# A change to a kernel

A Trainium2 kernel in Tile for eight cores. Each change is traced through the code before it is run; then its result is given, and at the end why.

## The inputs

From the reference program:

~~~python
kernel_name = 'mk_adj_resnorm_d4_adj_r2_817e0f'
~~~

The reference program's inputs, by name, type and shape, before any split over the cores:

~~~text
x: bfloat16 [2048, 256]
adj: bfloat16 [2048, 2048]
L0_gnn_W: bfloat16 [4, 64, 64]
L0_gnn_V: bfloat16 [4, 2, 64, 1]
L0_gnn_enc_bn_gamma: bfloat16 [256]
L0_gnn_enc_bn_beta: bfloat16 [256]
L0_gnn_enc_mlp_W: bfloat16 [256, 256]
L0_gnn_enc_mlp_b: bfloat16 [256]
L0_gnn_enc_mlp_bn_gamma: bfloat16 [256]
L0_gnn_enc_mlp_bn_beta: bfloat16 [256]
L0_gnn_dec_mlp_W: bfloat16 [256, 256]
L0_gnn_dec_mlp_b: bfloat16 [256]
L0_gnn_dec_mlp_bn_gamma: bfloat16 [256]
L0_gnn_dec_mlp_bn_beta: bfloat16 [256]
L1_gnn_W: bfloat16 [256, 256]
L2_gnn_Wq: bfloat16 [256, 256]
L2_gnn_bq: bfloat16 [256]
L2_gnn_Wk: bfloat16 [256, 256]
L2_gnn_bk: bfloat16 [256]
L2_gnn_Wv: bfloat16 [256, 256]
L2_gnn_bv: bfloat16 [256]
L3_gnn_W: bfloat16 [256, 256]
L3_gnn_b: bfloat16 [256]
~~~

## The kernel

This version passes the check below.

~~~python
import concourse.bass as bass
from concourse import mybir
from concourse.kernels.custom_comms.operand import get_peer_info
from concourse.libnrt import ArmIdentity
from concourse.masks import make_identity
CORES = ("core_a", "core_b", "hbm")
AF = mybir.ActivationFunctionType
OP = mybir.AluOpType
AX = mybir.AxisListType
BF = mybir.dt.bfloat16
F32 = mybir.dt.float32
I32 = mybir.dt.int32
ET = mybir.EngineType
EPS_BN = 1e-6
EPS_LN = 1e-5
EPS_DEG = 1e-8
def input_shard_spec():
    return {"x": (CORES, None), "adj": (CORES, None)}
def kernel(tc, ins, outs):
    nc = tc.nc
    groups = [list(range(8))]
    out = outs[0]
    with tc.sbuf_pool(name="sb", bufs=1) as sb:
        def tile(shape, dt, name, tag=None, bufs=1):
            return sb.tile(shape, dt, name=name, tag=tag or name, bufs=bufs)
        recv = {}
        half, quarter = ([128, 8, 256], BF), ([128, 8, 128], BF)
        for name, (shape, dt) in dict(
            f2=([128, 8, 256], BF), xw=([128, 8, 2, 4, 66], BF), st1=([128, 8, 12], F32),
            st2=([128, 8, 12], F32), h00=quarter, h01=quarter, h10=quarter, h11=quarter, st3=([128, 8, 12], F32),
            x100=quarter, x101=quarter, x110=quarter, x111=quarter,
            x2t0=half, x2t1=half, v=([128, 8, 2, 256], BF), x30=half, x31=half, o0=half, o1=half,
        ).items():
            recv[name] = tile(shape, dt, "g_" + name)
        names = list(recv)
        with tc.collective(replica_groups=groups, shared_outs=[t[120:128] if n == "f2" else t[:] for n, t in recv.items()], sems=len(names)) as cc:
            def gather(name, src, pattern="R p f -> S p R f", dst=None):
                sem = cc.sems[names.index(name)]
                dst = recv[name][:] if dst is None else dst
                inc = cc.remote_dma_broadcast_einops(dst, src, remote_sem=sem, repeat=pattern)
                cc.wait_inc(sem, inc, acquire=[dst])
                return recv[name]
            def collect(srcs, dst):
                by_place = {(a.logical, a.pa.rid): a.pa for a in (ArmIdentity(k, n=128) for k in range(128))}
                for arm in tc.SwitchCoreId([ET.Pool, ET.SP], n=128):
                    rank = arm.logical % 8
                    chip = [by_place[arm.logical - rank + r, arm.pa.rid] for r in range(8)]
                    routes = [get_peer_info(pa, chip[0]) for pa in chip]
                    if rank:
                        for name, src in srcs:
                            cc.remote_dma(recv[name][:, rank, :], src, remote_sem=cc.sems[names.index(name)], pid=routes[rank].peer_pid,
                                          routing_id=routes[rank].peer_routing_id, dma_engine_mask=routes[rank].peer_dma_mask)
                    else:
                        for c, (name, src) in enumerate(srcs):
                            nc.sync.dma_start(out=dst[:, c, 0], in_=src)
                            got = recv[name][:, 1:8, :]
                            cc.wait_inc(cc.sems[names.index(name)], sum(bin(p.peer_dma_mask).count("1") for p in routes[1:]), acquire=[got])
                            nc.sync.dma_start(out=dst[:, c, 1:8], in_=got)
            with tc.manual_schedule(engines={ET.PE, ET.DVE, ET.Activation}):
                body(tc, nc, sb, tile, ins, out, gather, recv, collect)
def body(tc, nc, sb, tile, ins, out, gather, recv, collect):
    V, S, PE, G = nc.vector, nc.scalar, nc.tensor, nc.gpsimd
    def ts(out, in0, s1, op0, s2=None, op1=None):
        if op1 is None:
            V.tensor_scalar(out=out, in0=in0, scalar1=s1, scalar2=None, op0=op0)
        else:
            V.tensor_scalar(out=out, in0=in0, scalar1=s1, scalar2=s2, op0=op0, op1=op1)
    def tt(out, a, b, op, eng=None):
        (eng or V).tensor_tensor(out=out, in0=a, in1=b, op=op)
    def stt(out, a, s, b, op0, op1):
        V.scalar_tensor_tensor(out=out, in0=a, scalar=s, in1=b, op0=op0, op1=op1)
    wl = tile([128, 2, 64], BF, "wl")
    nc.scalar.dma_start(out=wl[:], in_=ins["L0_gnn_W"][:, :, :].rearrange("(c h) d e -> (h d) c e", h=2))
    vb = tile([128, 2, 2, 64], BF, "vb")
    for hh, eng in enumerate((nc.sync, nc.scalar)):
        eng.dma_start(out=vb[hh * 64:(hh + 1) * 64].rearrange("p c k e -> p c (k e)"),
                      in_=ins["L0_gnn_V"][:, :, :, :].rearrange("(c t) k d o -> t c (k d o)", t=2)[hh:hh + 1].to_broadcast([64, 2, 128]))
    x = tile([128, 2, 256], BF, "x")
    nc.sync.dma_start(out=x[:], in_=ins["x"][:, :].rearrange("(c p) f -> p c f", p=128))
    adj = tile([128, 2, 2048], BF, "adj")
    for q in range(2):
        nc.sync.dma_start(out=adj[:, :, q * 1024:(q + 1) * 1024], in_=ins["adj"][:, q * 1024:(q + 1) * 1024].rearrange("(c p) j -> p c j", p=128))
    wnames = ["L0_gnn_enc_mlp_W", "L0_gnn_dec_mlp_W", "L1_gnn_W", "L2_gnn_Wq", "L2_gnn_Wk", "L2_gnn_Wv", "L3_gnn_W"]
    vec_names = ["L0_gnn_enc_bn_gamma", "L0_gnn_enc_bn_beta", "L0_gnn_enc_mlp_b", "L0_gnn_enc_mlp_bn_gamma",
                 "L0_gnn_enc_mlp_bn_beta", "L0_gnn_dec_mlp_b", "L0_gnn_dec_mlp_bn_gamma", "L0_gnn_dec_mlp_bn_beta",
                 "L2_gnn_bq"]
    nv = len(vec_names)
    wall = tile([128, len(wnames), 2, 256], BF, "wall")
    wload = {n: wall[:, k] for k, n in enumerate(wnames)}
    vecs = tile([16, 256], BF, "vecs")
    rows = tile([1, 2, 256], BF, "rows")
    ones = tile([128, 128], BF, "ones")
    V.memset(ones[:], 1.0)
    wv = tile([128, 2, 3, 128], BF, "wv")
    V.memset(wv[:], 0.0)
    warm = tile([128, 2], F32, "warm")
    S.activation(warm[:], ones[:, 0:2], AF.Sigmoid)
    ident = tile([128, 128], BF, "ident")
    make_identity(nc, ident[:])
    f2g = recv["f2"]
    G.memset(f2g[0:96], 0.0)
    G.memset(f2g[96:120], 0.0)
    bd = tile([128, 2, 128], BF, "bd")
    V.memset(bd[:], 0.0)
    xwo = tile([128, 2, 4, 66], BF, "xwo")
    V.memset(xwo[:, :, :, 64:66], 1.0)
    identf = tile([128, 8], F32, "identf")
    V.tensor_copy(identf[:], ident[:, 120:128])
    onecol = tile([128, 1], F32, "onecol")
    V.tensor_reduce(out=onecol[:], in_=identf[:, 4:8], axis=AX.X, op=OP.add)
    ident2 = tile([128, 128], BF, "ident2")
    ts(ident2[:], ident[:], 2.0, OP.mult)
    nmean = tile([128, 128], BF, "nmean")
    V.memset(nmean[:], -1.0 / 256.0)
    with tc.psum_pool(name="psA", bufs=1) as ps:
        def ptile(shape, dt, tag, bufs):
            return ps.tile(shape, dt, name=tag, tag=tag, bufs=bufs)
        def small(shape, dt):
            return ptile(shape, dt, "small", 2)
        def preheat(n):
            hz = small([128, 512], F32)
            for k in range(n):
                PE.matmul(hz[:], lhsT=ones[:], rhs=ones[:].unsqueeze(1).to_broadcast([128, 4, 128]), start=True, stop=True)
        preheat(6)
        px = small([128, 2, 2, 128], BF)
        for fc in range(2):
            for c in range(2):
                PE.transpose(px[:, fc, c, :], x[:, c, fc * 128:(fc + 1) * 128], ident[:])
        xt = tile([128, 2, 256], BF, "xt")
        S.copy(xt[:], px[:].rearrange("p a b c -> p a (b c)"))
        preheat(2)
        wvm = tile([128, 2, 2, 64], F32, "wvm")
        wvr = tile([128, 2, 2], F32, "wvr")
        tt(wvm[:], vb[:], wl[:].unsqueeze(2).to_broadcast([128, 2, 2, 64]), OP.mult)
        V.tensor_reduce(out=wvr[:], in_=wvm[:], axis=AX.X, op=OP.add)
        wvf = wv[:].rearrange("p a k b -> p (a k b)")
        for hh in range(2):
            rws = slice(hh * 64, (hh + 1) * 64)
            o = 120 + hh
            V.tensor_copy(wvf[rws, o:o + 387:386], wvr[rws, :, 1])
        for hh in range(2):
            rws = slice(hh * 64, (hh + 1) * 64)
            o = (1 + hh) * 128 + 124 + hh
            V.tensor_copy(wvf[rws, o:o + 387:386], wvr[rws, :, 0])
        p = small([128, 256], F32)
        for c in range(2):
            PE.matmul(p[:], lhsT=wv[:, c, 0, :], rhs=xt[:, c, :], start=(c == 0), stop=(c == 1))
        f2 = tile([128, 256], BF, "f2")
        ts(f2[:], p[:], onecol[:, 0:1], OP.add)
        gather("f2", f2[120:128], dst=f2g[120:128])
        f1 = tile([128, 4, 256], BF, "f1", "f1")
        for c in range(2):
            p = small([128, 2, 256], F32)
            for hh in range(2):
                PE.matmul(p[:, hh, :], lhsT=wv[:, c, 1 + hh, :], rhs=xt[:, c, :], start=True, stop=True)
            if c == 0:
                tt(f1[:, 0:2, :], p[:], identf[:, 0:2].unsqueeze(2).to_broadcast([128, 2, 256]), OP.add)
            else:
                for hh in range(2):
                    S.activation(f1[:, 2 + hh, :], p[:, hh, :], AF.Identity, bias=identf[:, 2 + hh:3 + hh])
        for hh in range(2):
            rws = slice(hh * 64, (hh + 1) * 64)
            V.tensor_copy(bd[rws, :, hh * 64:(hh + 1) * 64], wl[rws, :, :])
        p = small([128, 2, 2, 128], F32)
        for c in range(2):
            for fc in range(2):
                PE.matmul(p[:, c, fc, :], lhsT=xt[:, fc, c * 128:(c + 1) * 128], rhs=bd[:, fc, :], start=True, stop=True)
        S.copy(xwo[:, :, :, 0:64], p[:].rearrange("p c f (h d) -> p c (f h) d", d=64))
        xwg = gather("xw", xwo[:], pattern="R p c h d -> S p R c h d")
        V.memset(wall[:, :, 0, 0:1], 0.0)
        for n in wnames[:2]:
            nc.sync.dma_start(out=wload[n], in_=ins[n][:, :].rearrange("(c p) f -> p c f", p=128))
        for k, n in enumerate(vec_names):
            nc.sync.dma_start(out=vecs[k:k + 1, :], in_=ins[n][:].unsqueeze(0))
        for n in wnames[2:]:
            nc.sync.dma_start(out=wload[n], in_=ins[n][:, :].rearrange("(c p) f -> p c f", p=128))
        for k, n in enumerate(("L2_gnn_bv", "L3_gnn_b")):
            nc.sync.dma_start(out=rows[:, k, :], in_=ins[n][:].unsqueeze(0))
        adjt = tile([128, 16, 256], BF, "adjt")
        def adj_transpose(q, c, copy):
            p = small([128, 4, 128], BF)
            for k in range(4):
                jc = 4 * q + k
                PE.transpose(p[:, k, :], adj[:, c, jc * 128:(jc + 1) * 128], ident[:])
            copy(adjt[:, 4 * q:4 * q + 4, c * 128:(c + 1) * 128], p[:])
        et = [tile([128, 16, 256], BF, "et%d" % h) for h in range(4)]
        edge = tile([128, 16, 256], BF, "edge")
        dg = [tile([128, 2, 128], BF, "dg%d" % h) for h in range(4)]
        nmax = tile([128, 4, 2], BF, "nmax")
        wrow = tile([128, 4, 2], BF, "wrow")
        mxs, zs = {}, {}
        def z_group(g):
            h, q = divmod(g, 4)
            z = ptile([128, 4, 256], F32, "z", 2)
            for k in range(4):
                jc = 4 * q + k
                PE.matmul(z[:, k, :], lhsT=f2g[:, jc // 2, (jc % 2) * 128:(jc % 2 + 1) * 128], rhs=f1[:, h, :], start=True, stop=True)
            S.activation(et[h][:, 4 * q:4 * q + 4, :], z[:], AF.Sigmoid)
        def prod(h, q, eng=None):
            sl = slice(4 * q, 4 * q + 4)
            tt(et[h][:, sl, :], et[h][:, sl, :], adjt[:, sl, :], OP.mult, eng)
        def tree(h, n, eng=None):
            if n == 8:
                mx = mxs[h] = tile([128, 8, 256], BF, "mx%d" % h, "mx", 2)
                tt(mx[:], et[h][:, 0:8, :], et[h][:, 8:16, :], OP.max, eng)
            else:
                mx = mxs[h]
                tt(mx[:, 0:n, :], mx[:, 0:n, :], mx[:, n:2 * n, :], OP.max, eng)
        pmx = {}
        def max_transpose(h):
            p = pmx[h] = small([128, 2, 128], BF)
            for c in range(2):
                PE.transpose(p[:, c, :], mxs[h][:, 0, c * 128:(c + 1) * 128], ident[:])
        def max_diag(h):
            nm = tile([128, 2], F32, "nm%d" % h)
            V.tensor_reduce(out=nm[:], in_=pmx[h][:], axis=AX.X, op=OP.max, negate=True)
            for c in range(2):
                ts(dg[h][:, c, :], ident[:], nm[:, c:c + 1], OP.mult, 0.0, OP.min)
            ts(nmax[:, h, :], nm[:], 0.0, OP.min)
        mbs = {}
        def max_bcast_mm(h):
            mbs[h] = small([128, 256], F32)
            PE.matmul(mbs[h][:], lhsT=ones[:], rhs=dg[h][:].rearrange("p c i -> p (c i)"), start=True, stop=True)
        def max_bcast_copy(h):
            mb = tile([128, 256], BF, "mb%d" % h)
            V.tensor_copy(mb[:], mbs[h][:])
            mbs[h] = mb
        def sub(h, q):
            sl = slice(4 * q, 4 * q + 4)
            tt(et[h][:, sl, :], et[h][:, sl, :], mbs[h][:].unsqueeze(1).to_broadcast([128, 4, 256]), OP.add)
        def exp_sb(h, q):
            S.activation(et[h][:, 8 * q:8 * q + 8, :], et[h][:, 8 * q:8 * q + 8, :], AF.Exp)
        def exp_ps(h, q):
            db = dg[h][:].rearrange("p c i -> p (c i)").unsqueeze(1).to_broadcast([128, 2, 256])
            z = ptile([128, 4, 256], F32, "z", 2)
            for k in range(2):
                jc = 4 * q + 2 * k
                PE.matmul(z[:, 2 * k:2 * k + 2, :], lhsT=ident[:], rhs=et[h][:, jc:jc + 2, :], start=True, stop=False)
                PE.matmul(z[:, 2 * k:2 * k + 2, :], lhsT=ones[:], rhs=db, start=False, stop=True)
            S.activation(et[h][:, 4 * q:4 * q + 4, :], z[:], AF.Exp)
        def exp_one(h, q):
            S.activation(et[h][:, 4 * q:4 * q + 4, :], et[h][:, 4 * q:4 * q + 4, :], AF.Exp)
        acc, nmx, tot = [], [], []
        vsum = tile([128, 4, 66], F32, "vsum")
        nmxs = tile([128, 2, 4, 66], F32, "nmxs")
        def value_sum(qs):
            if 0 in qs:
                tot.append(ptile([128, 4, 66], F32, "acc", 2))
            for jc in qs:
                PE.matmul(tot[0][:], lhsT=ones[:], rhs=xwg[:, jc // 2, jc % 2, :, :].rearrange("p h d -> p (h d)"), start=(jc == 0), stop=(jc == 15))
        def edge_sum(c, qs):
            if 0 in qs:
                nmx.append(ptile([128, 4, 66], F32, "acc", 2))
            for jc in qs:
                PE.matmul(nmx[c][:], lhsT=edge[:, jc, c * 128:(c + 1) * 128],
                          rhs=xwg[:, jc // 2, jc % 2, :, :].rearrange("p h d -> p (h d)"), start=(jc == 0), stop=(jc == 15))
        def nonedge(c):
            tt(nmxs[:, c], vsum[:], nmx[c][:], OP.subtract)
        def att(h, qs=range(4)):
            for q in qs:
                for c in range(2):
                    if len(acc) <= c:
                        acc.append(ptile([128, 4, 66], F32, "acc", 2))
                    for jc in range(4 * q, 4 * q + 4):
                        PE.matmul(acc[c][:, h, 0:65], lhsT=et[h][:, jc, c * 128:(c + 1) * 128],
                                  rhs=xwg[:, jc // 2, jc % 2, h, 0:65], start=(jc == 0), stop=(jc == 15))
        araw = tile([128, 2, 4, 66], F32, "araw")
        def correct(h):
            for c in range(2):
                stt(araw[:, c, h, 0:65], nmxs[:, c, h, 0:65], wrow[:, h, c:c + 1], acc[c][:, h, 0:65], OP.mult, OP.subtract)
        r = tile([128, 2, 4], F32, "r")
        flag = tile([128, 2], F32, "flag")
        xa = tile([128, 2, 4, 64], BF, "xa")
        def finish(h0, h1):
            ts(r[:, :, h0:h1], araw[:, :, h0:h1, 64], -0.5, OP.min)
            V.reciprocal(r[:, :, h0:h1], r[:, :, h0:h1])
            for c in range(2):
                tt(xa[:, c, h0:h1], araw[:, c, h0:h1, 0:64], r[:, c, h0:h1].unsqueeze(2).to_broadcast([128, h1 - h0, 64]), OP.mult)
        def edge_only(h, q, eng=None):
            sl = slice(4 * q, 4 * q + 4)
            tt(et[h][:, sl, :], et[h][:, sl, :], edge[:, sl, :], OP.mult, eng)
        z_group(0)
        z_group(1)
        for k, (q, c) in enumerate((q, c) for q in range(4) for c in range(2)):
            adj_transpose(q, c, V.tensor_copy)
            if k in (2, 4, 6, 7):
                z_group({2: 2, 4: 3, 6: 4, 7: 5}[k])
        prod(0, 0, G)
        for q in range(1, 4):
            prod(0, q)
        for q in range(2):
            prod(1, q, G)
        tree(0, 8)
        tree(0, 4)
        tree(0, 2)
        tree(0, 1)
        ts(edge[:], adjt[:], 0.0, OP.not_equal)
        for g in range(6, 10):
            z_group(g)
            value_sum(range(3 * (g - 6), 3 * (g - 6) + 3))
        max_transpose(0)
        prod(1, 2)
        prod(1, 3)
        max_diag(0)
        z_group(10)
        value_sum(range(12, 16))
        z_group(11)
        z_group(12)
        max_bcast_mm(0)
        tree(1, 8)
        max_bcast_copy(0)
        z_group(13)
        edge_sum(0, range(0, 3))
        z_group(14)
        edge_sum(0, range(3, 6))
        for q in range(4):
            sub(0, q)
        z_group(15)
        tree(1, 4)
        tree(1, 2)
        tree(1, 1)
        for q in range(4):
            prod(2, q, G)
        for q in range(3):
            prod(3, q, G)
        edge_sum(0, range(6, 16))
        max_transpose(1)
        V.tensor_copy(vsum[:], tot[0][:])
        max_diag(1)
        for q in range(2):
            exp_sb(0, q)
        edge_sum(1, range(0, 6))
        exp_ps(1, 0)
        exp_ps(1, 1)
        edge_sum(1, range(6, 16))
        nonedge(0)
        tree(2, 8)
        tree(2, 4)
        tree(2, 2)
        tree(2, 1)
        nonedge(1)
        max_transpose(2)
        max_diag(2)
        exp_ps(1, 2)
        max_bcast_mm(2)
        max_bcast_copy(2)
        sub(2, 2)
        sub(2, 3)
        exp_ps(1, 3)
        exp_ps(2, 0)
        exp_ps(2, 1)
        exp_sb(2, 1)
        prod(3, 3)
        tree3 = mxs[3] = tile([128, 8, 256], BF, "mx3", "mx", 2)
        for k in (1, 0):
            tt(tree3[:, 4 * k:4 * k + 4], et[3][:, 4 * k:4 * k + 4, :], et[3][:, 4 * k + 8:4 * k + 12, :], OP.max)
        tree(3, 4)
        tree(3, 2)
        tree(3, 1)
        att(0)
        for q in range(4):
            edge_only(0, q, G)
        max_transpose(3)
        max_diag(3)
        max_bcast_mm(3)
        exp_ps(3, 0)
        exp_ps(3, 1)
        max_bcast_copy(3)
        sub(3, 2)
        sub(3, 3)
        S.activation(wrow[:], nmax[:], AF.Exp)
        att(1)
        for q in (2, 3):
            exp_one(3, q)
        pd = small([128, 2], F32)
        for c in range(2):
            for jc in range(16):
                PE.matmul(pd[:, c:c + 1], lhsT=adjt[:, jc, c * 128:(c + 1) * 128], rhs=ones[:, 0:1], start=(jc == 0), stop=(jc == 15))
        dd = tile([128, 4], F32, "dd")
        ts(dd[:, 0:2], pd[:], 1.0, OP.add)
        ts(dd[:, 2:4], pd[:], EPS_DEG, OP.add)
        correct(0)
        correct(1)
        finish(0, 2)
        att(2)
        for q in range(4):
            edge_only(2, q, G)
        correct(2)
        att(3)
        correct(3)
        finish(2, 4)
    with tc.psum_pool(name="psB", bufs=1, reuse_waits="tile") as ps:
        def small(shape, dt):
            return ps.tile(shape, dt, name="small", tag="small", bufs=4)
        def big(shape, dt):
            return ps.tile(shape, dt, name="big", tag="big", bufs=2)
        def wtile(shape, dt):
            return ps.tile(shape, dt, name="wt", tag="wt", bufs=1)
        hp = ps.tile([128, 512], F32, name="heat", tag="heat", bufs=1)
        def heat(n, gate=None):
            if gate is not None:
                PE.matmul(hp[0:1, 0:8], lhsT=gate.bitcast(BF)[:, 1:2], rhs=adj[:, 0, 0:8], start=True, stop=True)
            for k in range(n):
                PE.matmul(hp[:], lhsT=ident[:], rhs=adj[:, k % 2, 0:512], start=True, stop=True)
        def transposed(n):
            wt = tile([128, 2, 256], BF, "t_" + n)
            p = big([128, 2, 2, 128], BF)
            for a in range(2):
                for b in range(2):
                    PE.transpose(p[:, b, a, :], wload[n][:, a, b * 128:(b + 1) * 128], ident[:])
            S.copy(wt[:], p[:].rearrange("p a b c -> p a (b c)"))
            return wt
        def to_cols(src):
            res = []
            for fc in range(2):
                p = small([128, 2, 128], BF)
                for c in range(2):
                    PE.transpose(p[:, c, :], src[:, c, fc * 128:(fc + 1) * 128], ident[:])
                res.append(p[:].rearrange("p a b -> p (a b)"))
            return res
        def rsqrt_steps(out, var, eps, fold, name):
            n = out.shape[1]
            t = tile([128, 5, n], F32, name + "_rs")
            v, y, f, u, q = (t[:, k, :] for k in range(5))
            res = [lambda: ts(v, var, eps, OP.add) if isinstance(eps, float) else tt(v, var, eps, OP.add),
                   lambda: ts(y.bitcast(I32), v.bitcast(I32), -0.5, OP.mult, float(0x5F1FFFF9), OP.add)]
            if n > 2:
                res += [lambda: tt(u, y, y, OP.mult), lambda: tt(u, u, v, OP.mult)]
            else:
                res += [lambda k=k: stt(u[:, k:k + 1], y[:, k:k + 1], v[:, k:k + 1], y[:, k:k + 1], OP.mult, OP.mult) for k in range(n)]
            return res + [
                lambda: ts(f, y, 0.66314881, OP.mult) if fold is None else stt(f, y, 0.66314881, fold, OP.mult, OP.mult),
                lambda: stt(q, u, -2.6553948, u, OP.add, OP.mult),
                lambda: stt(out, q, 3.1702573, f, OP.add, OP.mult),
            ]
        def rsqrt(out, var, eps, fold, name):
            for step in rsqrt_steps(out, var, eps, fold, name):
                step()
        p = wtile([128, 2, 16], BF)
        for c in range(2):
            PE.transpose(p[:, c, 0:nv], vecs[0:nv, c * 128:(c + 1) * 128], ident[0:nv, 0:nv])
        vt = tile([128, 2, 16], F32, "vt")
        S.copy(vt[:, :, 0:nv], p[:, :, 0:nv])
        def vec(n):
            return vt[:, :, vec_names.index(n)]
        def bn_send(tag, srcs):
            st = tile([128, 2, 6], F32, "st_" + tag)
            for c in range(2):
                V.bn_stats(st[:, c, :], srcs[c])
            return gather(tag, st[:].rearrange("p a b -> p (a b)"))
        def bn_coef(tag, g, gamma, beta):
            mv = tile([128, 2, 2], F32, "mv_" + tag)
            sc = tile([128, 2], F32, "s_" + tag)
            nmean = tile([128, 2], F32, "nmean_" + tag)
            gv = g[:].rearrange("p r (c k) -> p c r k", c=2)
            for c in range(2):
                V.bn_aggr(mv[:, c, :], gv[:, c])
            if tag == "st3":
                heat(5, mv[:, 1, 1:2])
            steps = rsqrt_steps(sc[:], mv[:, :, 1], EPS_BN, vec(gamma), "bn_" + tag)
            for step in steps[:2]:
                step()
            ts(nmean[:], mv[:, :, 0], -1.0, OP.mult)
            for step in steps[2:]:
                step()
            t = tile([128, 2], F32, "t_" + tag)
            for c in range(2):
                stt(t[:, c:c + 1], nmean[:, c:c + 1], sc[:, c:c + 1], vec(beta)[:, c:c + 1], OP.mult, OP.add)
            return [sc[:, c:c + 1] for c in range(2)], [t[:, c:c + 1] for c in range(2)]
        def affine(dst, src, s, t):
            ts(dst[:, 0, :], src[0], s[0], OP.mult, t[0], OP.add)
            S.activation(dst[:, 1, :], src[1], AF.Identity, bias=t[1], scale=s[1])
        def linear_t(w, src, add=None):
            res = []
            for ec in range(2):
                p = small([128, 256], F32)
                if add is not None:
                    PE.matmul(p[:], lhsT=ident[:], rhs=add[:, ec, :], start=True, stop=False)
                for k in range(2):
                    PE.matmul(p[:], lhsT=w[:, k, ec * 128:(ec + 1) * 128], rhs=src[:, k, :], start=(add is None and k == 0), stop=(k == 1))
                res.append(p)
            return res
        def elu(dst, u, full, b, name):
            m = tile([128, 2, 256], F32, name + "_m", "elu_m", 1)
            e = tile([128, 2, 256], F32, name + "_e", "elu_e", 1)
            d = tile([128, 2, 256], F32, name + "_d", "elu_d", 1)
            if b is None:
                ts(m[:, 0], u[0][:], 0.0, OP.min)
                S.activation(m[:, 1], u[1][:], AF.Relu, scale=-1.0)
                bm = [-1.0, -1.0]
            else:
                ts(m[:, 0], u[0][:], b[0][:, 0:1], OP.add, 0.0, OP.min)
                S.activation(m[:, 1], u[1][:], AF.Relu, bias=b[2][:, 1:2], scale=-1.0)
                bm = [b[1][:, c:c + 1] for c in range(2)]
            heat(4)
            S.activation(e[:, 0], m[:, 0], AF.Exp)
            S.activation(e[:, 1], m[:, 1], AF.Exp, scale=-1.0)
            stt(d[:, 0], full[0][:], bm[0], m[:, 0], OP.add, OP.subtract)
            stt(d[:, 1], full[1][:], bm[1], m[:, 1], OP.add, OP.add)
            for c in range(2):
                tt(dst[:, c], d[:, c], e[:, c], OP.add)
        def bias_cols(n):
            t = tile([128, 2, 2], F32, "b_" + n)
            ts(t[:, 0, :], vec(n), -1.0, OP.add)
            ts(t[:, 1, :], vec(n), -1.0, OP.mult)
            return vec(n), t[:, 0, :], t[:, 1, :]
        xct = to_cols(xa[:].rearrange("p c h d -> p c (h d)"))
        g1 = bn_send("st1", xct)
        wenct = transposed("L0_gnn_enc_mlp_W")
        heat(1)
        p = wtile([128, 2, 128], BF)
        for c in range(2):
            PE.transpose(p[:, c, :], bd[:, c, :], ident[:])
        bdt = tile([128, 2, 128], BF, "bdt")
        S.copy(bdt[:], p[:])
        wdect = transposed("L0_gnn_dec_mlp_W")
        heat(1)
        wqt = transposed("L2_gnn_Wq")
        heat(1)
        wkt = transposed("L2_gnn_Wk")
        heat(6)
        edge_only(1, 0)
        s1, t1 = bn_coef("st1", g1, "L0_gnn_enc_bn_gamma", "L0_gnn_enc_bn_beta")
        xnt = tile([128, 2, 256], BF, "xnt")
        affine(xnt, xct, s1, t1)
        benc = bias_cols("L0_gnn_enc_mlp_b")
        bdec = bias_cols("L0_gnn_dec_mlp_b")
        u = linear_t(wenct, xnt)
        full = linear_t(wenct, xnt, xnt)
        ht = tile([128, 2, 256], BF, "ht")
        elu(ht, u, full, benc, "elu1")
        hr = tile([128, 2, 256], BF, "hr")
        hg = []
        for c in range(2):
            p = small([128, 2, 128], BF)
            for fc in range(2):
                PE.transpose(p[:, fc, :], ht[:, fc, c * 128:(c + 1) * 128], ident[:])
            (V.tensor_copy if c else S.copy)(hr[:, c, :], p[:].rearrange("p a b -> p (a b)"))
            hg.append([gather("h%d%d" % (c, f), hr[:, c, f * 128:(f + 1) * 128]) for f in range(2)])
            if c == 0:
                g2 = bn_send("st2", [ht[:, c, :] for c in range(2)])
        ts(flag[:], araw[:, :, 0, 64], -0.5, OP.is_lt)
        rp = tile([128, 2, 4], F32, "rp")
        stt(rp[:], r[:], -1.0, flag[:].unsqueeze(2).to_broadcast([128, 2, 4]), OP.mult, OP.mult)
        dfl = tile([128, 2, 128], BF, "dfl")
        for c in range(2):
            ts(dfl[:, c, :], ident[:], flag[:, c:c + 1], OP.mult)
        pf = wtile([128, 256], F32)
        PE.matmul(pf[:], lhsT=ones[:], rhs=dfl[:].rearrange("p c i -> p (c i)"), start=True, stop=True)
        ddi = tile([128, 4], F32, "ddi")
        steps = rsqrt_steps(ddi[:], dd[:], 0.0, None, "deg")
        for h, q in ((1, 1), (1, 2), (1, 3), (3, 0), (3, 1), (3, 2), (3, 3)):
            edge_only(h, q)
            steps.pop(0)()
        w3t = transposed("L3_gnn_W")
        heat(6)
        s2, t2 = bn_coef("st2", g2, "L0_gnn_enc_mlp_bn_gamma", "L0_gnn_enc_mlp_bn_beta")
        w1 = wload["L1_gnn_W"]
        p = small([128, 2, 256], F32)
        for k in range(2):
            PE.matmul(p[:, k, :], lhsT=ident[:], rhs=w1[:, k, :], start=True, stop=False)
            for j in range(2):
                PE.matmul(p[:, k, :], lhsT=nmean[:], rhs=w1[:, j, :], start=False, stop=(j == 1))
        w1h = tile([128, 2, 256], BF, "w1h")
        w1l = tile([128, 2, 256], BF, "w1l")
        w1f = tile([128, 2, 256], F32, "w1f", "x1q")
        S.copy(w1h[:], p[:])
        S.copy(w1f[:], p[:])
        wm = tile([128, 3], F32, "wm")
        wvc = tile([128, 2, 256], BF, "wvc")
        bvc = tile([1, 256], BF, "bvc")
        wvl = wload["L2_gnn_Wv"]
        for k in range(2):
            S.activation(wvc[:, k, :], wvl[:, k, :], AF.Copy, scale=-1.0 / 256.0, accum_out=wm[:, k:k + 1])
        S.activation(bvc[:], rows[:, 0, :], AF.Copy, scale=-1.0 / 256.0, accum_out=wm[0:1, 2:3])
        for k in range(2):
            S.activation(wvc[:, k, :], wvl[:, k, :], AF.Identity, bias=wm[:, k:k + 1])
        S.activation(bvc[:], rows[:, 0, :], AF.Identity, bias=wm[0:1, 2:3])
        t2f = tile([128, 2, 256], F32, "t2f", "f1")
        for c in range(2):
            ts(t2f[:, c, :], pf[:], t2[c], OP.mult)
        dsq = tile([128, 4], F32, "dsq")
        tt(dsq[:], dd[:], ddi[:], OP.mult)
        edd = tile([128, 4], F32, "edd")
        ts(edd[:], dd[:], EPS_LN, OP.mult)
        yr = tile([128, 2, 4, 64], BF, "yr")
        ac = [big([128, 4, 64], F32) for c in range(2)]
        for cj in range(2):
            for f in range(2):
                for c in range(2):
                    for h in (2 * f, 2 * f + 1):
                        for rk in range(8):
                            PE.matmul(ac[c][:, h, :], lhsT=et[h][:, 2 * rk + cj, c * 128:(c + 1) * 128],
                                      rhs=hg[cj][f][:, rk, (h % 2) * 64:(h % 2 + 1) * 64],
                                      start=(cj == 0 and rk == 0 and h == 0), stop=(cj == 1 and rk == 7), skip_group_check=True)
        for c in range(2):
            tt(yr[:, c], ac[c][:], rp[:, c, :].unsqueeze(2).to_broadcast([128, 4, 64]), OP.mult)
        p = to_cols(yr[:].rearrange("p c h d -> p c (h d)"))
        yt = tile([128, 2, 256], BF, "yt")
        u = []
        for c in range(2):
            stt(yt[:, c, :], p[c], s2[c], t2f[:, c, :], OP.mult, OP.add)
            u.append(small([128, 256], F32))
            PE.matmul(u[c][:], lhsT=bdt[:, c, :], rhs=yt[:, c, :], start=True, stop=True)
        yct = tile([128, 2, 256], BF, "yct")
        elu(yct, u, u, None, "elu2")
        u = linear_t(wdect, yct)
        full = linear_t(wdect, yct, yct)
        gt = tile([128, 2, 256], F32, "gt")
        elu(gt, u, full, bdec, "elu3")
        g3 = bn_send("st3", [gt[:, c, :] for c in range(2)])
        tt(w1l[:], w1f[:], w1h[:], OP.subtract)
        pw = [small([128, 256], F32) for c in range(2)]
        for w in (w1h, w1l):
            for c in range(2):
                for k in range(2):
                    PE.matmul(pw[c][:], lhsT=xt[:, k, c * 128:(c + 1) * 128], rhs=w[:, k, :], start=(w is w1h and k == 0), stop=False)
        heat(2)
        s3, t3 = bn_coef("st3", g3, "L0_gnn_dec_mlp_bn_gamma", "L0_gnn_dec_mlp_bn_beta")
        zt = tile([128, 2, 256], BF, "zt")
        affine(zt, [gt[:, c, :] for c in range(2)], s3, t3)
        pre = []
        for c in range(2):
            p = big([128, 256], F32)
            PE.matmul(p[:], lhsT=ident[:], rhs=x[:, c, :], start=True, stop=False, skip_group_check=True)
            pre.append(p)
        for fc in range(2):
            for c in range(2):
                PE.matmul(pre[c][:, fc * 128:(fc + 1) * 128], lhsT=zt[:, fc, c * 128:(c + 1) * 128], rhs=ident[:],
                          start=False, stop=(fc == 1), skip_group_check=True)
        for c in range(2):
            for k in range(4):
                PE.matmul(pw[c][:], lhsT=zt[:, k // 2, c * 128:(c + 1) * 128], rhs=(w1h, w1l)[k % 2][:, k // 2, :],
                          start=False, stop=(k == 3))
        def ln_stats(pre, eps, fold, name, prep=None):
            mv = tile([128, 2, 2], F32, name + "_mv")
            st = tile([128, 2, 6], F32, name + "_st")
            y = tile([128, 2], F32, name + "_y")
            for c in range(2):
                if prep is not None:
                    prep(c)
                V.bn_stats(st[:, c, :], pre[c])
                if c:
                    V.bn_aggr(mv[:, 0, :], st[:, 0, :])
            V.bn_aggr(mv[:, 1, :], st[:, 1, :])
            if name == "ln1":
                heat(3)
            rsqrt(y[:], mv[:, :, 1], eps, fold, name)
            return [mv[:, c, 0:1] for c in range(2)], y
        def normalize(dst, pre, m, y):
            ts(dst, pre, m, OP.subtract, y, OP.mult)
        m, y = ln_stats([p[:] for p in pre], EPS_LN, ddi[:, 0:2], "ln1")
        x1s = tile([128, 2, 256], BF, "x1s")
        x1g = []
        for c in range(2):
            if c:
                S.activation(x1s[:, c, :], pw[c][:], AF.Identity, scale=y[:, c:c + 1])
            else:
                ts(x1s[:, c, :], pw[c][:], y[:, c:c + 1], OP.mult)
            x1g.append([gather("x1%d%d" % (c, f), x1s[:, c, f * 128:(f + 1) * 128]) for f in range(2)])
        x1q = tile([128, 2, 256], F32, "x1q")
        yq = tile([128, 2], F32, "ln1_yq")
        tt(yq[:], y[:], dd[:, 0:2], OP.mult)
        for c in range(2):
            normalize(x1q[:, c, :], pre[c][:], m[c], yq[:, c:c + 1])
        p = wtile([128, 2, 256], F32)
        for dc in range(2):
            for ec in range(2):
                PE.matmul(p[:, dc, :], lhsT=wqt[:, ec, dc * 128:(dc + 1) * 128], rhs=wkt[:, ec, :], start=(ec == 0), stop=(ec == 1))
        mqk = tile([128, 2, 256], BF, "mqk")
        S.mul(mqk[:], p[:], 1.0 / 16.0)
        bqb = tile([128, 2], BF, "bqb")
        S.copy(bqb[:], vec("L2_gnn_bq"))
        p = wtile([128, 2], F32)
        for kc in range(2):
            for ec in range(2):
                PE.matmul(p[:, kc:kc + 1], lhsT=wkt[:, ec, kc * 128:(kc + 1) * 128], rhs=bqb[:, ec:ec + 1], start=(ec == 0), stop=(ec == 1))
        gb = tile([128, 2], F32, "gb")
        S.mul(gb[:], p[:], 1.0 / 16.0)
        p = wtile([128, 256], F32)
        PE.matmul(p[:], lhsT=ones[0:1, :], rhs=rows[:, 1, :], start=True, stop=True)
        b3b = tile([128, 256], F32, "b3b")
        S.copy(b3b[:], p[:])
        heat(5)
    with tc.psum_pool(name="psC", bufs=1, reuse_waits="tile") as ps:
        def stile(shape, dt):
            return ps.tile(shape, dt, name="s", tag="s", bufs=5)
        def ttile(shape, dt):
            return ps.tile(shape, dt, name="t", tag="t", bufs=2)
        heats = []
        def heat(n, gate=None):
            if not heats:
                heats.append(ps.tile([128, 512], F32, name="heat", tag="o", bufs=1))
            if gate is not None:
                PE.matmul(heats[0][0:1, 0:8], lhsT=gate.bitcast(BF)[:, 1:2], rhs=adj[:, 0, 0:8], start=True, stop=True)
            for k in range(n):
                PE.matmul(heats[0][:], lhsT=ident[:], rhs=adj[:, k % 2, 0:512], start=True, stop=True)
        sps, nms = {}, {}
        def bias(c, q, get):
            cj, r4 = divmod(q, 2)
            p = sps[c, q] = get([128, 512], F32)
            av = adj[:, c, :].rearrange("p (r j i) -> p r j i", j=2, i=128)[:, 4 * r4:4 * r4 + 4, cj, :]
            PE.matmul(p[:], lhsT=ident2[:], rhs=av, start=True, stop=False)
        def adj_block(p, g, c, cj, start=False):
            for rk in range(8):
                PE.matmul(p[c][:], lhsT=adjt[:, 2 * rk + cj, c * 128:(c + 1) * 128], rhs=g[cj][:, rk, :],
                          start=(start and rk == 0), stop=(cj == 1 and rk == 7))
        p = [ttile([128, 256], F32) for c in range(2)]
        for c in range(2):
            PE.matmul(p[c][:], lhsT=ident[:], rhs=x1s[:, c, :], start=True, stop=False, skip_group_check=True)
        for cj, f, c in ((0, 0, 0), (0, 0, 1), (0, 1, 0), (0, 1, 1), (1, 0, 0), (1, 1, 0), (1, 0, 1), (1, 1, 1)):
            if True:
                if True:
                    for rk in range(8):
                        PE.matmul(p[c][:, f * 128:(f + 1) * 128], lhsT=adjt[:, 2 * rk + cj, c * 128:(c + 1) * 128], rhs=x1g[cj][f][:, rk, :],
                                  start=False, stop=(cj == 1 and rk == 7), skip_group_check=True)
        heat(1)
        for q in range(4):
            bias(0, q, stile)
        bias(1, 0, stile)
        heat(2)
        pre2 = tile([128, 2, 256], F32, "pre2")
        m, y = ln_stats([pre2[:, c, :] for c in range(2)], edd[:, 0:2], None, "ln2",
                        lambda c: stt(pre2[:, c, :], p[c][:], 0.0, x1q[:, c, :], OP.max, OP.add))
        x2b = tile([128, 2, 256], BF, "x2b")
        x2t = tile([128, 2, 2, 128], BF, "x2t")
        x2tg = []
        for c in range(2):
            normalize(x2b[:, c, :], pre2[:, c, :], m[c], y[:, c:c + 1])
            p = ttile([128, 2, 128], BF)
            for fc in range(2):
                PE.transpose(p[:, fc, :], x2b[:, c, fc * 128:(fc + 1) * 128], ident[:])
            (V.tensor_copy if c else S.copy)(x2t[:, c], p[:])
            x2tg.append(gather("x2t%d" % c, x2t[:, c].rearrange("p a b -> p (a b)")))
        heat(2)
        x2 = tile([128, 2, 256], F32, "x2", "gt")
        p = ttile([128, 2, 256], F32)
        for kc in range(2):
            for c in range(2):
                for k in range(2):
                    PE.matmul(p[:, kc, c * 128:(c + 1) * 128], lhsT=mqk[:, k, kc * 128:(kc + 1) * 128], rhs=x2t[:, c, k, :], start=(k == 0), stop=(k == 1))
        gtt = tile([128, 2, 256], BF, "gtt")
        for c in range(2):
            ts(gtt[:, c, :], p[:, c, :], gb[:, c:c + 1], OP.add)
        p = ttile([128, 2, 256], F32)
        for c in range(2):
            for fc in range(2):
                PE.matmul(p[:, c, :], lhsT=x2t[:, c, fc, :], rhs=wvc[:, fc, :], start=(fc == 0), stop=False)
            PE.matmul(p[:, c, :], lhsT=ones[0:1, :], rhs=bvc[:], start=False, stop=True)
        vo = tile([128, 2, 256], BF, "vo")
        S.copy(vo[:], p[:])
        nb2 = tile([128, 2], F32, "nb2")
        for c in range(2):
            stt(nb2[:, c:c + 1], m[c], -1.0, y[:, c:c + 1], OP.mult, OP.mult)
            S.activation(x2[:, c, :], pre2[:, c, :], AF.Identity, bias=nb2[:, c:c + 1], scale=y[:, c:c + 1])
        vg = gather("v", vo[:], pattern="R p c f -> S p R c f")
        pt = tile([128, 16, 2, 128], BF, "pt")
        rs = tile([128, 2], F32, "rs")
        pre = tile([128, 2, 256], F32, "pre3", "x1q")
        prs = [tile([128, 2048], BF, "pr%d" % c, "mx", 2) for c in range(2)]
        rqs = [tile([128, 4], F32, "rq%d" % c) for c in range(2)]
        mqs = [tile([128, 4], F32, "mq%d" % c) for c in range(2)]
        def score(c, q):
            cj, r4 = divmod(q, 2)
            p = sps[c, q]
            for kc in range(2):
                kv = x2tg[cj][:].rearrange("p r (k i) -> p r k i", k=2)[:, 4 * r4:4 * r4 + 4, kc, :]
                PE.matmul(p[:], lhsT=gtt[:, kc, c * 128:(c + 1) * 128], rhs=kv, start=False, stop=(kc == 1))
            V.tensor_reduce(out=mqs[c][:, q:q + 1], in_=p[:], axis=AX.X, op=OP.max)
        def row_max(c):
            nms[c] = tile([128, 1], F32, "l2nm%d" % c)
            V.tensor_reduce(out=nms[c][:], in_=mqs[c][:], axis=AX.X, op=OP.max, negate=True)
        def soft(c, q):
            S.activation(prs[c][:, q * 512:(q + 1) * 512], sps[c, q][:], AF.Exp, bias=nms[c][:, 0:1], accum_out=rqs[c][:, q:q + 1])
        fps = {}
        def flip(c, q, get):
            p = fps[c, q] = get([128, 4, 128], BF)
            for k in range(4):
                PE.transpose(p[:, k, :], prs[c][:, (4 * q + k) * 128:(4 * q + k + 1) * 128], ident[:])
        def unload(c, q):
            V.tensor_copy(pt[:, 4 * q:4 * q + 4, c, :], fps[c, q][:])
        ops = ps.tile([128, 2, 256], F32, name="o", tag="o", bufs=1)
        op = [ops[:, c, :] for c in range(2)]
        def attend(c, q):
            for k in range(4 * q, 4 * q + 4):
                cj, rk = divmod(k, 8)
                PE.matmul(op[c], lhsT=pt[:, k, c, :], rhs=vg[:, rk, cj, :], start=(k == 0), stop=(k == 15))
        def divide(c):
            V.tensor_reduce(out=rs[:, c:c + 1], in_=rqs[c][:], axis=AX.X, op=OP.add)
            V.reciprocal(rs[:, c:c + 1], rs[:, c:c + 1])
        def residual(c):
            stt(pre[:, c, :], op[c], rs[:, c:c + 1], x2[:, c, :], OP.mult, OP.add)
        mv3 = tile([128, 2, 2], F32, "ln3_mv")
        st3 = tile([128, 2, 6], F32, "ln3_st")
        y3 = tile([128, 2], F32, "ln3_y")
        xc = tile([128, 2, 256], BF, "xc")
        xct = tile([128, 2, 2, 128], BF, "xct3")
        x3s = tile([128, 2, 256], BF, "x3s")
        x3g, xws = [], []
        steps3 = [rsqrt_steps(y3[:, c:c + 1], mv3[:, c, 1:2], EPS_LN, ddi[:, 2 + c:3 + c], "ln3%d" % c) for c in range(2)]
        def ln3_stats(c):
            V.bn_stats(st3[:, c, :], pre[:, c, :])
            V.bn_aggr(mv3[:, c, :], st3[:, c, :])
        def ln3_scaled(c):
            S.copy(xc[:, c, :], pre[:, c, :])
        def ln3_flip(c, get):
            p = get([128, 2, 128], BF)
            for fc in range(2):
                PE.transpose(p[:, fc, :], xc[:, c, fc * 128:(fc + 1) * 128], ident[:])
            S.copy(xct[:, c], p[:])
        def ln3_linear(c, get):
            p = get([128, 256], F32)
            for fc in range(2):
                PE.matmul(p[:], lhsT=xct[:, c, fc, :], rhs=w3t[:, fc, :], start=(fc == 0), stop=(fc == 1))
            xws.append(p)
        x3q = tile([128, 2, 256], F32, "x3q", "pre2")
        x3h = tile([128, 2, 256], BF, "x3h")
        x3l = tile([128, 2, 256], BF, "x3l")
        yq = tile([128, 2], F32, "ln3_yq")
        def x3_residual(c):
            tt(yq[:, c:c + 1], y3[:, c:c + 1], dd[:, 2 + c:3 + c], OP.mult)
            normalize(x3q[:, c, :], pre[:, c, :], mv3[:, c, 0:1], yq[:, c:c + 1])
            stt(x3q[:, c, :], b3b[:], dsq[:, 2 + c:3 + c], x3q[:, c, :], OP.mult, OP.add)
            S.copy(x3h[:, c, :], x3q[:, c, :])
            tt(x3l[:, c, :], x3q[:, c, :], x3h[:, c, :], OP.subtract, V if c else G)
        def ln3_send(c):
            S.activation(x3s[:, c, :], xws[c][:], AF.Identity, scale=y3[:, c:c + 1])
            x3g.append(gather("x3%d" % c, x3s[:, c, :]))
        score(0, 0)
        score(0, 1)
        bias(1, 1, ttile)
        bias(1, 2, ttile)
        score(0, 2)
        score(0, 3)
        row_max(0)
        for q in range(3):
            score(1, q)
        for q in range(4):
            soft(0, q)
        bias(1, 3, stile)
        score(1, 3)
        flip(0, 0, stile)
        unload(0, 0)
        row_max(1)
        for q in range(4):
            soft(1, q)
        flip(0, 1, stile)
        attend(0, 0)
        unload(0, 1)
        flip(0, 2, stile)
        attend(0, 1)
        unload(0, 2)
        divide(0)
        flip(0, 3, stile)
        unload(0, 3)
        attend(0, 2)
        flip(1, 0, ttile)
        unload(1, 0)
        attend(0, 3)
        residual(0)
        ln3_scaled(0)
        flip(1, 1, ttile)
        unload(1, 1)
        flip(1, 2, stile)
        flip(1, 3, stile)
        unload(1, 2)
        attend(1, 0)
        unload(1, 3)
        divide(1)
        attend(1, 1)
        ln3_flip(0, stile)
        ln3_stats(0)
        for step in steps3[0]:
            step()
        attend(1, 2)
        ln3_linear(0, stile)
        attend(1, 3)
        ln3_send(0)
        x3_residual(0)
        residual(1)
        ln3_scaled(1)
        ln3_stats(1)
        ln3_flip(1, stile)
        for step in steps3[1]:
            step()
        ln3_linear(1, stile)
        ln3_send(1)
        x3_residual(1)
    with tc.psum_pool(name="psD", bufs=1, reuse_waits="tile") as ps:
        p = [ps.tile([128, 256], F32, name="big", tag="big", bufs=2) for c in range(2)]
        for c in range(2):
            adj_block(p, x3g, c, 0, start=True)
        for c in range(2):
            for a in (x3h, x3l):
                PE.matmul(p[c][:], lhsT=ident[:], rhs=a[:, c, :], start=False, stop=False)
            adj_block(p, x3g, c, 1)
        x4 = tile([128, 2, 256], BF, "x4")
        mv = tile([128, 2, 2], F32, "ln4_mv")
        st = tile([128, 2, 6], F32, "ln4_st")
        y = tile([128, 2], F32, "ln4_y")
        nb = tile([128, 1], F32, "ln4_nb")
        s0, s1 = (rsqrt_steps(y[:, c:c + 1], mv[:, c, 1:2], edd[:, 2 + c:3 + c], None, "ln4%d" % c) for c in range(2))
        V.bn_stats(st[:, 0, :], p[0][:])
        V.bn_aggr(mv[:, 0, :], st[:, 0, :])
        for step in s0[:3]:
            step()
        V.bn_stats(st[:, 1, :], p[1][:])
        s0[3]()
        s0[4]()
        V.bn_aggr(mv[:, 1, :], st[:, 1, :])
        s0[5]()
        s1[0]()
        ts(nb[:], mv[:, 0, 0:1], -1.0, OP.mult, y[:, 0:1], OP.mult)
        S.activation(x4[:, 0, :], p[0][:], AF.Identity, bias=nb[:, 0:1], scale=y[:, 0:1])
        for step in s1[1:]:
            step()
        normalize(x4[:, 1, :], p[1][:], mv[:, 1, 0:1], y[:, 1:2])
        ov = out[:, :].rearrange("(r c p) f -> p c r f", p=128, c=2)
        collect([("o%d" % c, x4[:, c, :]) for c in range(2)], ov)
~~~

## The check

Each version is built for the chip and then run in the instruction-level simulator with its race detector on. The run must end, and the outputs must be finite and agree with the reference within bounds. A version can fail by a data race, a semaphore race, a deadlock, NaN or inf, wrong values, a read of memory that it has not written, or a refusal by the build. The simulator fills memory that was never written with NaN and refuses most reads of bytes that still belong to an earlier tile. Tile gives a tile its slot at its first write; tiles of one tag take their slots in the order in which the code first writes them, while other ready work may be reordered; a deadlock over slots is found when the kernel is built. The race detector takes semaphore waits and drains, with what follows from them, as order. Queue order serves between TensorE's matmuls and transposes, except in the row-tile case below; on another engine it does not order a compute instruction's write after an earlier compute instruction's read, whatever the distance. It also counts as data races, when nothing orders them, two engines on one PSUM bank and 32-partition quadrant, reads included; two matmuls from different row tiles of one tiling mode into one bank and quadrant; and two Pool instructions in which different Q7 cores both read or both write the same 16 partitions, the cores being counted from each operand's start partition. A wait on an engine's compute instruction covers its earlier compute instructions. Most reads of SBUF or PSUM bytes last written under another tensor's name are refused, padding included.

## Change 1, to the kernel above

~~~diff
--- before.py
+++ after.py
@@ -177,8 +177,8 @@
         for k, n in enumerate(("L2_gnn_bv", "L3_gnn_b")):
             nc.sync.dma_start(out=rows[:, k, :], in_=ins[n][:].unsqueeze(0))
         adjt = tile([128, 16, 256], BF, "adjt")
-        def adj_transpose(q, c, copy):
-            p = small([128, 4, 128], BF)
+        def adj_transpose(q, c, copy, tag):
+            p = ptile([128, 4, 128], BF, tag, 2)
             for k in range(4):
                 jc = 4 * q + k
                 PE.transpose(p[:, k, :], adj[:, c, jc * 128:(jc + 1) * 128], ident[:])
@@ -241,19 +241,19 @@
         def exp_one(h, q):
             S.activation(et[h][:, 4 * q:4 * q + 4, :], et[h][:, 4 * q:4 * q + 4, :], AF.Exp)
         acc, nmx, tot = [], [], []
-        vsum = tile([128, 4, 66], F32, "vsum")
-        nmxs = tile([128, 2, 4, 66], F32, "nmxs")
+        vsum = tile([128, 2, 66], F32, "vsum")
+        nmxs = tile([128, 2, 2, 66], F32, "nmxs")
         def value_sum(qs):
             if 0 in qs:
-                tot.append(ptile([128, 4, 66], F32, "acc", 2))
+                tot.append(ptile([128, 2, 66], F32, "acc", 2))
             for jc in qs:
-                PE.matmul(tot[0][:], lhsT=ones[:], rhs=xwg[:, jc // 2, jc % 2, :, :].rearrange("p h d -> p (h d)"), start=(jc == 0), stop=(jc == 15))
+                PE.matmul(tot[0][:], lhsT=ones[:], rhs=xwg[:, jc // 2, jc % 2, 2:4, :].rearrange("p h d -> p (h d)"), start=(jc == 0), stop=(jc == 15))
         def edge_sum(c, qs):
             if 0 in qs:
-                nmx.append(ptile([128, 4, 66], F32, "acc", 2))
+                nmx.append(ptile([128, 2, 66], F32, "acc", 2))
             for jc in qs:
                 PE.matmul(nmx[c][:], lhsT=edge[:, jc, c * 128:(c + 1) * 128],
-                          rhs=xwg[:, jc // 2, jc % 2, :, :].rearrange("p h d -> p (h d)"), start=(jc == 0), stop=(jc == 15))
+                          rhs=xwg[:, jc // 2, jc % 2, 2:4, :].rearrange("p h d -> p (h d)"), start=(jc == 0), stop=(jc == 15))
         def nonedge(c):
             tt(nmxs[:, c], vsum[:], nmx[c][:], OP.subtract)
         def att(h, qs=range(4)):
@@ -267,7 +267,10 @@
         araw = tile([128, 2, 4, 66], F32, "araw")
         def correct(h):
             for c in range(2):
-                stt(araw[:, c, h, 0:65], nmxs[:, c, h, 0:65], wrow[:, h, c:c + 1], acc[c][:, h, 0:65], OP.mult, OP.subtract)
+                if h < 2:
+                    ts(araw[:, c, h, 0:65], acc[c][:, h, 0:65], -1.0, OP.mult)
+                else:
+                    stt(araw[:, c, h, 0:65], nmxs[:, c, h - 2, 0:65], wrow[:, h, c:c + 1], acc[c][:, h, 0:65], OP.mult, OP.subtract)
         r = tile([128, 2, 4], F32, "r")
         flag = tile([128, 2], F32, "flag")
         xa = tile([128, 2, 4, 64], BF, "xa")
@@ -282,37 +285,38 @@
         z_group(0)
         z_group(1)
         for k, (q, c) in enumerate((q, c) for q in range(4) for c in range(2)):
-            adj_transpose(q, c, V.tensor_copy)
-            if k in (2, 4, 6, 7):
-                z_group({2: 2, 4: 3, 6: 4, 7: 5}[k])
+            adj_transpose(q, c, V.tensor_copy, "acc" if k % 4 > 1 else "small")
+            if k in (3, 5, 7):
+                z_group({3: 2, 5: 3, 7: 4}[k])
         prod(0, 0, G)
         for q in range(1, 4):
             prod(0, q)
+        z_group(5)
         for q in range(2):
             prod(1, q, G)
         tree(0, 8)
+        z_group(6)
         tree(0, 4)
         tree(0, 2)
+        prod(1, 2)
         tree(0, 1)
         ts(edge[:], adjt[:], 0.0, OP.not_equal)
-        for g in range(6, 10):
+        for g in range(7, 11):
             z_group(g)
-            value_sum(range(3 * (g - 6), 3 * (g - 6) + 3))
+            value_sum(range(4 * (g - 7), 4 * (g - 7) + 4))
         max_transpose(0)
-        prod(1, 2)
         prod(1, 3)
         max_diag(0)
-        z_group(10)
-        value_sum(range(12, 16))
         z_group(11)
+        edge_sum(0, range(0, 5))
         z_group(12)
         max_bcast_mm(0)
         tree(1, 8)
         max_bcast_copy(0)
         z_group(13)
-        edge_sum(0, range(0, 3))
+        edge_sum(0, range(5, 10))
         z_group(14)
-        edge_sum(0, range(3, 6))
+        edge_sum(0, range(10, 16))
         for q in range(4):
             sub(0, q)
         z_group(15)
@@ -323,33 +327,26 @@
             prod(2, q, G)
         for q in range(3):
             prod(3, q, G)
-        edge_sum(0, range(6, 16))
+        edge_sum(1, range(0, 16))
         max_transpose(1)
         V.tensor_copy(vsum[:], tot[0][:])
         max_diag(1)
         for q in range(2):
             exp_sb(0, q)
-        edge_sum(1, range(0, 6))
         exp_ps(1, 0)
         exp_ps(1, 1)
-        edge_sum(1, range(6, 16))
+        for q in range(4):
+            edge_only(0, q, G)
         nonedge(0)
         tree(2, 8)
         tree(2, 4)
         tree(2, 2)
         tree(2, 1)
+        exp_ps(1, 2)
         nonedge(1)
         max_transpose(2)
         max_diag(2)
-        exp_ps(1, 2)
-        max_bcast_mm(2)
-        max_bcast_copy(2)
-        sub(2, 2)
-        sub(2, 3)
         exp_ps(1, 3)
-        exp_ps(2, 0)
-        exp_ps(2, 1)
-        exp_sb(2, 1)
         prod(3, 3)
         tree3 = mxs[3] = tile([128, 8, 256], BF, "mx3", "mx", 2)
         for k in (1, 0):
@@ -357,38 +354,40 @@
         tree(3, 4)
         tree(3, 2)
         tree(3, 1)
-        att(0)
-        for q in range(4):
-            edge_only(0, q, G)
+        for q in range(3):
+            exp_ps(2, q)
         max_transpose(3)
         max_diag(3)
+        exp_ps(2, 3)
         max_bcast_mm(3)
-        exp_ps(3, 0)
-        exp_ps(3, 1)
         max_bcast_copy(3)
-        sub(3, 2)
-        sub(3, 3)
+        sub(3, 0)
+        sub(3, 1)
+        exp_one(3, 0)
+        exp_ps(3, 2)
+        exp_one(3, 1)
+        for q in range(4):
+            edge_only(1, q)
         S.activation(wrow[:], nmax[:], AF.Exp)
-        att(1)
-        for q in (2, 3):
-            exp_one(3, q)
+        exp_ps(3, 3)
+        att(2)
+        for q in range(4):
+            edge_only(2, q, G)
+        att(0)
+        correct(2)
+        correct(0)
         pd = small([128, 2], F32)
         for c in range(2):
             for jc in range(16):
                 PE.matmul(pd[:, c:c + 1], lhsT=adjt[:, jc, c * 128:(c + 1) * 128], rhs=ones[:, 0:1], start=(jc == 0), stop=(jc == 15))
+        att(1)
+        att(3)
         dd = tile([128, 4], F32, "dd")
         ts(dd[:, 0:2], pd[:], 1.0, OP.add)
         ts(dd[:, 2:4], pd[:], EPS_DEG, OP.add)
-        correct(0)
         correct(1)
-        finish(0, 2)
-        att(2)
-        for q in range(4):
-            edge_only(2, q, G)
-        correct(2)
-        att(3)
         correct(3)
-        finish(2, 4)
+        finish(0, 4)
     with tc.psum_pool(name="psB", bufs=1, reuse_waits="tile") as ps:
         def small(shape, dt):
             return ps.tile(shape, dt, name="small", tag="small", bufs=4)
@@ -519,7 +518,6 @@
         heat(1)
         wkt = transposed("L2_gnn_Wk")
         heat(6)
-        edge_only(1, 0)
         s1, t1 = bn_coef("st1", g1, "L0_gnn_enc_bn_gamma", "L0_gnn_enc_bn_beta")
         xnt = tile([128, 2, 256], BF, "xnt")
         affine(xnt, xct, s1, t1)
@@ -549,9 +547,10 @@
         PE.matmul(pf[:], lhsT=ones[:], rhs=dfl[:].rearrange("p c i -> p (c i)"), start=True, stop=True)
         ddi = tile([128, 4], F32, "ddi")
         steps = rsqrt_steps(ddi[:], dd[:], 0.0, None, "deg")
-        for h, q in ((1, 1), (1, 2), (1, 3), (3, 0), (3, 1), (3, 2), (3, 3)):
-            edge_only(h, q)
-            steps.pop(0)()
+        for q in range(4):
+            edge_only(3, q)
+            for step in steps[2 * q:2 * q + 2]:
+                step()
         w3t = transposed("L3_gnn_W")
         heat(6)
         s2, t2 = bn_coef("st2", g2, "L0_gnn_enc_mlp_bn_gamma", "L0_gnn_enc_mlp_bn_beta")
~~~

### Trace

1. Hunks, in order.
- `adj_transpose` gains `tag`; its PSUM tile goes to "small" or "acc", both bufs 2.
- `vsum`, `nmxs`, `tot` and `nmx` shrink to heads 2 and 3; the `xwg` slice becomes `2:4`.
- `correct(h)` for h<2 becomes a negation of `acc`.
- Interleaving: z groups, `value_sum` in fours, `edge_sum(0)` in 5/5/6, `edge_sum(1)` in one block before the `vsum` copy.
- `edge_only(0, ., G)` and `edge_only(1, .)` move ahead of their `att`; head 2's broadcast/sub/`exp_sb` is removed for four `exp_ps`; head 3 has sub and `exp_one` on q 0,1 and `exp_ps` on 2,3.
- `att` order is 2,0,1,3; there is one `finish(0, 4)`.
- In psB, `edge_only(1, .)` is gone; `edge_only(3, .)` is interleaved with two steps each.

2. Does dropping the correction for heads 0 and 1 change the value? Before: off an edge, `et` is exp(0 - max), which is `wrow`, so `acc` held the edge sum plus wrow times the nonedge sum, and `araw` = nmxs*wrow - acc = -(edge sum). Now `et[0]` and `et[1]` are multiplied by `edge` (0 or 1, exact in bf16) before `att`, so `acc` is the edge sum and `ts(..., -1.0, OP.mult)` gives the same negative number. `flag` reads `araw[:, :, 0, 64]` with `is_lt -0.5`; an edgeless row gives 0 and stays unflagged. The values agree.

3. Is the masking really ahead of each `att`, and only for those heads? Head 0: `exp_sb(0, q)`, then four `edge_only(0, q, G)`, then `att(0)`; RAW on `et[0]` orders PE after Pool. Head 1: `exp_ps(1, 0..3)`, four `edge_only(1, q)`, then `att(1)`. Head 2: `att(2)` comes first, then `edge_only(2, q, G)`. Head 3: `att(3)`, and the mask in psB. Heads 2 and 3 therefore carry nonedge terms, and `correct` subtracts them with index h-2 in 0..1. All four `et` are masked before the second use with `hg`.

4. Sliced shapes. `xwg[:, jc // 2, jc % 2, 2:4, :]` is 2x66, contiguous, 132 columns, matching `[128, 2, 66]`. `nonedge(c)` has `vsum` in SBUF and `nmx[c]` in PSUM, one PSUM input. `stt` has `nmxs` in SBUF and `acc` in PSUM. The new `ts` has one PSUM input and an fp32 SBUF output. All are legal; every column read (0:64 and 64, or all 132) is written.

5. Exp coverage. Head 2: `exp_ps(2, 0..2)`, then `exp_ps(2, 3)`, each adding `dg[2]` by the ones matmul; `max_diag(2)` precedes. No reader of `mbs[2]` remains. Head 3: `max_bcast_copy(3)`, `sub(3, 0)`, `sub(3, 1)`, `exp_one(3, 0)`, `exp_one(3, 1)`, and `exp_ps(3, 2)`, `exp_ps(3, 3)`. Each quarter gets its max and its exp once. `wrow` follows all four `max_diag`.

6. z groups: 0,1; k=3 gives 2; k=5 gives 3; k=7 gives 4; then 5, 6, 7..10, 11, 12, 13, 14, 15. Is any product written before its sigmoid? `prod(0, 3)` follows group 3; `prod(1, 0)` and `prod(1, 1)` follow 5; `prod(1, 2)` follows `z_group(6)`; `prod(1, 3)` follows 7; `prod(2)` and `prod(3)` follow 15. No product is early. `value_sum` trips are 0-3, 4-7, 8-11, 12-15; `edge_sum(0)` is 0-4, 5-9, 10-15. Start falls at jc 0 and stop at 15 in each.

7. PSUM tags. small 2 + z 2x2 + acc 2 = 8 banks, as before. A transpose tile is 4*128*2 = 1024 B, under acc's 1056 B and under one bank. The "acc" first writes run: k=2, 3, 6, 7, `tot`, `nmx[0]`, `nmx[1]`, `acc[0]`, `acc[1]`. With two slots A and B: k2 A, k3 B, k6 A, k7 B, tot A, nmx0 B, nmx1 needs A, acc0 needs B, acc1 needs A. Each transpose tile is freed by its own `V.tensor_copy`.

8. Can nmx1 deadlock? `edge_sum(1, range(0, 16))` is now written before `V.tensor_copy(vsum[:], tot[0][:])`, the last reader of slot A's holder. PE stalls at its first matmul until that copy is done. What stands in front of the copy on DVE? `max_diag(0)`, `tree(1, ...)`, `max_bcast_copy(0)`, `sub(0, q)`. Their inputs are z groups up to 7, `max_transpose(0)` and `max_bcast_mm(0)`, all earlier on PE. `max_transpose(1)`, behind the stalled matmul, is read only by `max_diag(1)`, after the copy. ACT ahead of it needs z groups up to 15, also earlier on PE. There is no cycle; a slot is taken at the first write, and the copy belongs to another queue. What remains is how `manual_schedule`, whose body is not printed, handles a blocked head.

9. acc0 and acc1: `nonedge(0)` and `nonedge(1)` free B and A, both written before `att(2)`, and they need only `edge_sum` results and `vsum`. The mx tag: mx2 takes mx0's slot after `max_transpose(0)`, mx3 takes mx1's after `max_transpose(1)`; both come earlier on PE.

10. Accumulation in the acc bank. `att(2)` finishes jc 15 for both c (separate banks) before `att(0)` issues its start. A start clears the bits of the whole 2 KiB bank, not the data, as the Trainium skill's PSUM page states; head 2's finished sums survive, and no later matmul adds to those columns. The same holds for 1 and then 3.

11. Bank conflict: `correct(2)` and `correct(0)` are traced after `att(0)`, and `att(1)` after them, on the same tiles. Tile serializes a same-bank pair of two engines, so DVE waits for `att(0)` and `att(1)` waits for both corrects. `pd` lies in "small", whose earlier holders pmx3 and mbs3 are already read by DVE.

12. Pool: the added position of `edge_only(0, q, G)` has `prod(3, 2, G)` before it and `edge_only(2, 0, G)` after. All start at partition 0, so each Q7 core keeps its own 16 partitions. `edge` comes from DVE and is tracked.

13. psB: `steps` for n=4 has 2+2+3 = 7 entries; slices 0:2, 2:4, 4:6, 6:8 run all seven in order. `dd` is written before. `finish(0, 4)` fills `r` and `xa` for all heads before `to_cols` and `rp`. SBUF only shrinks (`vsum`, `nmxs`, no mb2).

14. Weighing: no certain fault was met. The riskiest new access is the first matmul of `edge_sum(1, ...)` into the slot still held by `tot`; it closes because `V.tensor_copy(vsum[:], tot[0][:])` depends on nothing behind it on PE. A slot deadlock at the build is the remaining, smaller possibility. The forecast is that the version passes.

Verdict before the run: it passes the check (chance of passing: 80 in 100).

### Result

The version passed the check.

## Why change 1 passed

A near version read memory that it had not written, or went out of bounds:

~~~text
concourse.bass_interp.WorkerFailure: Worker process crashed during simulation: 1 (exit code 1), 2 (exit code 1), 3 (exit code 1), 4 (exit code 1), 5 (exit code 1), 6 (exit code 1), 7 (exit code 1), 8 (exit code 1)
Worker 1 raised RuntimeError: Attempt to read data for sbuf tensor et1_236 (id: 50) accessed memory that's uninitialized
(The other workers' errors are in this exception's `raised`, and on stderr.)
~~~

From that version to this one:

~~~diff
--- before.py
+++ after.py
@@ -292,7 +292,7 @@
         for q in range(1, 4):
             prod(0, q)
+        z_group(5)
         for q in range(2):
             prod(1, q, G)
-        z_group(5)
         tree(0, 8)
         z_group(6)
@@ -381,7 +381,6 @@
             for jc in range(16):
                 PE.matmul(pd[:, c:c + 1], lhsT=adjt[:, jc, c * 128:(c + 1) * 128], rhs=ones[:, 0:1], start=(jc == 0), stop=(jc == 15))
-        att(3, range(3))
         att(1)
-        att(3, range(3, 4))
+        att(3)
         dd = tile([128, 4], F32, "dd")
         ts(dd[:, 0:2], pd[:], 1.0, OP.add)
~~~

The place that the near version broke is the order between a sigmoid group and the product that reads it. `z_group(g)` writes `et[h]` with h, q = divmod(g, 4), so `z_group(5)` is the first write of chunks 4 to 7 of `et[1]`. `prod(1, 1, G)` reads exactly those chunks. The change drops group 5 from the transpose loop, whose last call is now `z_group(4)` at k=7, and places `z_group(5)` itself.

In the near version that call stood after `for q in range(2): prod(1, q, G)`. The product for q=1 was therefore traced before any write of its input. No read-after-write edge can arise from a later write, and the message says so: "et1_236 ... accessed memory that's uninitialized". The message names the tensor, not the chunk. By the code it is chunks 4 to 7: chunks 0 to 3 come from group 4, already written, and every other product on `et[1]` follows its group.

In this version `z_group(5)` precedes the loop, so Pool waits for the sigmoid. The other products also follow their groups: `prod(1, 2)` follows `z_group(6)`, and `prod(1, 3)` follows `z_group(7)`.

The second hunk cannot be the reported fault, since `att(3, ...)` reads `et[3]`, but it removes another one. In the near version `att(1)` put its start matmuls between `att(3, range(3))` and `att(3, range(3, 4))`, in the same banks. A start clears the written-bits of the whole bank, so head 3's matmul at jc 12 would overwrite its sum over jc 0 to 11 instead of adding to it. The message does not test this.

The rule comes from the check and the message: for most reads, a tile's bytes must be written, in traced order, before they are read.

On a chip. No chip run of this version is shown, and a pass in the simulator leaves that open.

The trace in hindsight. The forecast was right. Step 6 decided it: "`prod(1, 0)` and `prod(1, 1)` follow 5" is the very order the near version lacked, and it was checked for every product. Recounted numbers hold: banks 2 + 4 + 2 = 8, 1056 B per acc tile, acc transposes at k = 2, 3, 6, 7, and seven rsqrt steps for n = 4. Step 10 closed the order of the second hunk: each head's group is finished before the next start in its bank. One phrase of step 1 is loose: "two steps each" does not fit seven steps over four masks, and the last mask is followed by one, as the slices of step 13 give. Step 8 left open how `manual_schedule`, whose body is not printed, treats a blocked PE head; the pass settles that this order builds and runs without a slot deadlock. Step 14 named that slot wait, not the sigmoid order, as the riskiest access; step 6 had already closed the order."}

To carry over. When calls that fill a tile in chunks are moved among calls that work on it in place, list for each reader which call first writes its chunk and confirm that call is traced earlier, since a later write creates no wait for the reader.
